# A change to a kernel

A Trainium2 kernel in raw Bass. Each change is traced through the code before it is run; then its result is given, and at the end why.

## The inputs

From the reference program:

~~~python
kernel_name = 'mk_macaron_d2_jaxref_r8_fcd4b0'
~~~

The reference program's inputs, by name, type and shape:

~~~text
L0_attn_x: float32 [16, 256, 128]
L0_attn_Wq: float32 [256, 128]
L0_attn_bq: float32 [256]
L0_attn_Wk: float32 [256, 128]
L0_attn_bk: float32 [256]
L0_attn_Wv: float32 [128, 128]
L0_attn_bv: float32 [128]
L0_attn_Wo: float32 [128, 128]
L0_attn_bo: float32 [128]
L0_attn_head_norm_w: float32 [16, 8]
L0_attn_lq1: float32 [16, 8]
L0_attn_lk1: float32 [16, 8]
L0_attn_lq2: float32 [16, 8]
L0_attn_lk2: float32 [16, 8]
L0_ffn_router_w: float32 [8, 128]
L0_ffn_experts_bias: float32 [8]
L0_ffn_w1: float32 [8, 128, 256]
L0_ffn_w3: float32 [8, 128, 256]
L0_ffn_w2: float32 [8, 256, 128]
L0_ffn_sw1: float32 [1, 128, 256]
L0_ffn_sw3: float32 [1, 128, 256]
L0_ffn_sw2: float32 [1, 256, 128]
L1_attn_q_w: float32 [128, 128]
L1_attn_k_w: float32 [128, 128]
L1_attn_v_w: float32 [128, 128]
L1_attn_o_w: float32 [128, 128]
L1_attn_cs_w1: float32 [32, 128]
L1_attn_cs_b1: float32 [32]
L1_attn_cs_w2: float32 [16, 32]
L1_attn_cs_b2: float32 [16]
L1_attn_decay_params: float32 [16, 8]
L1_ffn_ln_gamma: float32 [128]
L1_ffn_ln_beta: float32 [128]
L1_ffn_fc1_q: int32 [128, 512]
L1_ffn_fc1_scales: float32 [1, 512]
L1_ffn_fc1_bias: float32 [512]
L1_ffn_fc2_q: int32 [512, 128]
L1_ffn_fc2_scales: float32 [4, 128]
L1_ffn_fc2_bias: float32 [128]
~~~

## The kernel

This version passes the check below. Parts that the changes do not touch are left out, as marked.

~~~python
from contextlib import ExitStack
import numpy as np
import concourse.bass as bass
from concourse import mybir
F32 = mybir.dt.float32
F32R = mybir.dt.float32r
F16 = mybir.dt.float16
BF16 = mybir.dt.bfloat16
I32 = mybir.dt.int32
ALU = mybir.AluOpType
ACT = mybir.ActivationFunctionType
AX = mybir.AxisListType
P = 128
TG = 4
GN = TG * P
# ... lines 16 to 18 left out
SLOT = 256
SLOTS = 39
ROW = 2 * P + 4
# ... lines 22 to 26 left out
        self.engine, self.sem, self.n = engine, sem, 0
# ... lines 28 to 32 left out
class Names:
# ... lines 34 to 40 left out
    def sem(self, name):
        sem = self.nc.alloc_semaphore(f"{self.prefix}_{name}")
        self.sems.append(sem)
        return sem
    def sb(self, name, shape, dt):
        return self.ctx.enter_context(self.nc.sbuf_tensor(f"{self.prefix}_{name}", shape, dt))
    def ps(self, name, shape, dt):
        return self.ctx.enter_context(self.nc.psum_tensor(f"{self.prefix}_{name}", shape, dt))
# ... lines 49 to 55 left out
        self.engine, self.sem, self.per_round = engine, sem, per_round
    def begin(self, g):
        self.g, self.k = g, 0
    def __call__(self, instruction, apart=None):
# ... lines 60 to 68 left out
class ExpertWeights:
    def __init__(self, nc, ctx, w, tiles):
        self.w = w
        D, E = w["router_T"].shape
        NE, H = E + 1, w["w1"].shape[2]
        NC = H // P
        nm = Names(nc, ctx, "exp")
        self.up_hi = nm.sb("up_hi", [P, NE, 2, H], F16)
        self.up_lo = nm.sb("up_lo", [P, NE, 2, H], F16)
        self.down_hi = nm.sb("down_hi", [P, NE, NC, P], F16)
        self.down_lo = nm.sb("down_lo", [P, NE, NC, P], F16)
# ... lines 80 to 98 left out
        self.before = nm.sb("before", [P, P], F32)
# ... lines 100 to 102 left out
        self.xs = nc.dram_tensor("exp_xs", [rows, ROW], F16, kind="Internal").ap()
# ... lines 104 to 106 left out
    def load_consts(self, sp):
        w, E = self.w, self.region.shape[1]
        sp.dma_start(self.router[:], w["router_T"]).then_inc(self.consts_in, 16)
        sp.dma_start(self.rbias[:], w["router_bias"].broadcast_to([P, E])).then_inc(self.consts_in, 16)
        sp.dma_start(self.before[:], w["earlier"]).then_inc(self.consts_in, 16)
        sp.dma_start(self.region[:], w["region"].broadcast_to([P, E])).then_inc(self.consts_in, 16)
        sp.dma_start(self.slot_row[:], w["slot_row"].broadcast_to([P, SLOTS])).then_inc(self.consts_in, 16)
# ... lines 114 to 116 left out
def sorted_moe(nc, tag, x, ident, neghalf, made, ew, first_layer, fetched_here, x_in=None, later=None, deq=None, ahead=0):
# ... lines 118 to 120 left out
    H = ew.up_hi.shape[3]
    NC = H // P
    NT = x.shape[1] - TG
    NG = NT // TG
# ... lines 125 to 133 left out
    def tiles_of(b):
        return slice(BATCHES[b][0] * TG, BATCHES[b][1] * TG)
# ... lines 136 to 145 left out
    with ExitStack() as ctx:
        nm = Names(nc, ctx, tag)
        if first_layer:
            up = nm.sb("up", [P, NE, 2, H], F32)
            down = nm.sb("down", [P, NE, NC, P], F32)
# ... lines 151 to 201 left out
        if deq:
            w1 = nm.sb("w1", list(deq.hi1.shape), F32)
            w1g = nm.sb("w1g", list(deq.hi1.shape), F32)
# ... lines 205 to 268 left out
        def _(sp):
            if first_layer:
# ... lines 271 to 274 left out
                sp.dma_start(down[:, 0:E], w["w2"].rearrange("e (c p) d -> p e c d", p=P)).then_inc(down_in, 16)
                sp.dma_start(down[:, E], w["sw2"][0].rearrange("(c p) d -> p c d", p=P)).then_inc(down_in, 16)
            if later:
                later.load(sp)
            if first_layer:
                sp.wait_ge(zeroed, 2)
                spare = ew.xs[E * REGION:E * REGION + P * PAD]
                sp.dma_start(spare.rearrange("(p r) d -> p (r d)", p=P), ew.zeros[:]).then_inc(spare_in, 16)
            def fetch_rows(s):
# ... lines 284 to 287 left out
                sp.dma_start(xg[:, s % XR], ew.xs[bass.ds(row, SLOT)].rearrange("(j p) d -> p j d", p=P)).then_inc(row_in[s % XR], 16)
# ... lines 289 to 301 left out
        def _(pool):
# ... lines 303 to 306 left out
            def scatter(g):
# ... lines 308 to 311 left out
                for t in range(g * TG, (g + 1) * TG):
                    for k in range(2):
                        nc.gpsimd.indirect_dma_start(
                            out=ew.xs, out_offset=bass.IndirectOffsetOnAxis(ap=rows[:, k, t:t + 1], axis=0),
                            in_=xh_of(g)[:, t - g * TG], in_offset=None).then_inc(scattered, 16)
            def pads():
                pool.wait_ge(pads_ready, 1)
                for k, unit in enumerate((PAD, 1)):
                    nc.gpsimd.indirect_dma_start(
                        out=ew.xs.rearrange("(n r) d -> n (r d)", r=unit),
# ... lines 322 to 349 left out
        def _(a):
# ... lines 351 to 370 left out
            def shared_act(g):
                for c in range(NC):
                    n = g * NC + c
# ... lines 374 to 377 left out
            def shared_high(g):
                for c in range(NC):
                    n = g * NC + c
                    a.wait_ge(s_h, n + 1)
                    if n >= HR:
                        a.wait_ge(s_done, (n - HR) // NC + 1)
# ... lines 384 to 436 left out
        def _(dve):
            step = Steps(dve, dve_own, 0)
            step.begin(0)
            def statistics(g):
# ... lines 441 to 444 left out
                step(last, made)
                for t in range(g * TG, (g + 1) * TG):
                    last = nc.vector.bn_aggr(mv[:, t], stats[:, t])
                step(last)
                nc.vector.tensor_scalar(var[:, g * TG:(g + 1) * TG], mv[:, g * TG:(g + 1) * TG, 1], LN_EPS, None,
                                        ALU.add).then_inc(var_ready, 1)
            def shift_of(g):
                dve.wait_ge(rstd_ready, g - ahead + 1)
                tiles = slice(g * TG, (g + 1) * TG)
                nc.vector.scalar_tensor_tensor(shift[:, tiles], mv[:, tiles, 0], -1.0, rstd[:, tiles], ALU.mult,
                                               ALU.mult).then_inc(shift_ready, 1)
            def low(g):
                dve.wait_ge(xn_hi, g - ahead + 1)
                rows_of = xh_of(g)
                nc.vector.tensor_tensor(rows_of[:, :, P:2 * P], xn[:, g % 2], rows_of[:, :, 0:P], ALU.subtract).then_inc(xn_lo, 1)
            def first_of_equals(k, values, b):
                n = size_of(b)
                flat = "p t e -> p (t e)"
                step(nc.vector.tensor_reduce(top[:, k, 0:n], values[:, 0:n], op=ALU.max, axis=AX.X))
                step(nc.vector.tensor_tensor(equal[:, 0:n], values[:, 0:n], top[:, k, 0:n].unsqueeze(2).broadcast_to([P, n, E]), ALU.is_equal))
                step(nc.vector.tensor_tensor_scan(count[:, 0:n].rearrange(flat), going[:, 0:n].rearrange(flat), equal[:, 0:n].rearrange(flat),
                                                  0.0, ALU.mult, ALU.add))
                step(nc.vector.scalar_tensor_tensor(chosen[:, k, 0:n], count[:, 0:n], 1.0, equal[:, 0:n], ALU.is_equal, ALU.mult))
            def route(b):
                n, tiles = size_of(b), tiles_of(b)
                dve.wait_ge(logits_in_psum, BATCHES[b][1] - ahead)
                step(nc.vector.tensor_tensor(logits[:, 0:n], r_ps[:, tiles], ew.rbias[:].unsqueeze(1).broadcast_to([P, n, E]), ALU.add))
                first_of_equals(0, logits, b)
                step(nc.vector.scalar_tensor_tensor(rest[:, 0:n], chosen[:, 0, 0:n], LAST, logits[:, 0:n], ALU.mult, ALU.add))
                first_of_equals(1, rest, b)
                nc.vector.tensor_tensor(either[:, b, 0:n], chosen[:, 0, 0:n], chosen[:, 1, 0:n], ALU.add).then_inc(either_ready, 1)
                nc.vector.tensor_tensor(gap[:, tiles], top[:, 0, 0:n], top[:, 1, 0:n], ALU.subtract).then_inc(gap_ready, 1)
                step(nc.vector.tensor_tensor(rest[:, 0:n], chosen[:, 0, 0:n], ew.region[:].unsqueeze(1).broadcast_to([P, n, E]), ALU.mult))
                words = xh_of(BATCHES[b][0], n // TG)[:, :, 2 * P:].bitcast(F32)
                nc.vector.tensor_reduce(words[:, :, 0], rest[:, 0:n], op=ALU.add, axis=AX.X)
            def place_rows(b):
                n, tiles = size_of(b), tiles_of(b)
                dve.wait_ge(ranks_in_psum, b + 1)
                step(nc.vector.tensor_tensor(base[:, 0:n], c_ps[:, b % 2, 0:n], run[:].unsqueeze(1).broadcast_to([P, n, E]), ALU.add))
                nc.vector.tensor_tensor(placed[:, :, 0:n], chosen[:, :, 0:n], base[:, 0:n].unsqueeze(1).broadcast_to([P, 2, n, E]), ALU.mult)
                step(nc.vector.tensor_tensor(run[:], run[:], c_ps[:, b % 2, n], ALU.add))
                with nc.allow_low_precision(reason="whole numbers below 2**24"):
                    nc.vector.tensor_reduce(rows[:, :, tiles], placed[:, :, 0:n], op=ALU.add, axis=AX.X).then_inc(rows_ready, 1)
            def make_pads():
                step(nc.vector.tensor_tensor(ends[:], run[:], ew.pad_of[:, 0:E], ALU.mult))
                step(nc.vector.tensor_reduce(end[:], ends[:], op=ALU.add, axis=AX.X))
                place, spare = ew.pad_of[:, E:E + 1], ew.pad_of[:, E + 1:E + 2]
                nc.vector.tensor_tensor(one_row[:], end[:], place, ALU.add)
                step(nc.vector.tensor_scalar(end_up[:], end[:], float(PAD - 1), None, ALU.add))
                step(nc.vector.tensor_scalar(end_up[:], end_up[:], PAD.bit_length() - 1, None, ALU.logical_shift_right))
                nc.vector.tensor_tensor(pad_rows[:, 0:1], end_up[:], place, ALU.add)
                nc.vector.tensor_tensor(to_spare[:], spare, one_row[:], ALU.subtract)
                step(nc.vector.tensor_scalar(covered[:], end_up[:], float(PAD), None, ALU.mult))
                step(nc.vector.tensor_tensor(covered[:], one_row[:], covered[:], ALU.is_ge))
                step(nc.vector.tensor_tensor(to_spare[:], to_spare[:], covered[:], ALU.mult))
                nc.vector.tensor_tensor(pad_rows[:, 1:2], one_row[:], to_spare[:], ALU.add).then_inc(pads_ready, 1)
            def make_tables():
                slot_no = ew.slot_row[:].unsqueeze(2).broadcast_to([P, SLOTS, E])
                step(nc.vector.tensor_tensor(n_of[:], run[:], ew.region[:], ALU.subtract))
                nslots = NT * P // SLOT
                step(nc.vector.tensor_tensor(filled[:], n_of[:].unsqueeze(2).broadcast_to([P, E, nslots]),
                                             ew.slot_row[:, 0:nslots].unsqueeze(1).broadcast_to([P, E, nslots]), ALU.is_gt))
                step(nc.vector.tensor_reduce(slots_of[:], filled[:], op=ALU.add, axis=AX.X))
                step(nc.vector.tensor_scalar(slots_of[:], slots_of[:], float(SLOT), None, ALU.mult))
                nc.vector.tensor_scalar(jump[:], slots_of[:], -1.0, float(REGION), ALU.mult, ALU.add)
                step(nc.vector.tensor_tensor_scan(upto[:], all_one[:], slots_of[:], 0.0, ALU.mult, ALU.add))
                step(nc.vector.tensor_tensor(passed[:], slot_no, upto[:].unsqueeze(1).broadcast_to([P, SLOTS, E]), ALU.is_ge))
                with nc.allow_low_precision(reason="whole numbers below 2**24"):
                    nc.vector.tensor_reduce(expert_tab[:], passed[:], op=ALU.add, axis=AX.X)
                step(nc.vector.tensor_tensor(moved[:], passed[:], jump[:].unsqueeze(1).broadcast_to([P, SLOTS, E]), ALU.mult))
                step(nc.vector.tensor_reduce(slot_at[:], moved[:], op=ALU.add, axis=AX.X))
                step(nc.vector.tensor_tensor(slot_at[:], slot_at[:], ew.slot_row[:], ALU.add))
                step(nc.vector.tensor_scalar(own_region[:], expert_tab[:], float(REGION), None, ALU.mult))
                nc.vector.tensor_copy(row_tab[:], slot_at[:]).then_inc(tables_ready, 1)
            def gates():
                dve.wait_ge(tgap_ready, 1)
                nc.vector.tensor_scalar(gate[:, 0, 0:NT], tgap[:], 0.25, 0.25, ALU.mult, ALU.add)
                step(nc.vector.tensor_scalar(gate[:, 1, 0:NT], tgap[:], -0.25, 0.25, ALU.mult, ALU.add))
            def split_low(e, n):
                dve.wait_ge(up_hi_done, n + 1)
                nc.vector.tensor_tensor(ew.up_lo[:, e], up[:, e], ew.up_hi[:, e], ALU.subtract).then_inc(up_split, 1)
            def split_down(part):
                dve.wait_ge(down_in, 32)
                step(nc.vector.tensor_copy(ew.down_hi[:, part], down[:, part]))
                nc.vector.tensor_tensor(ew.down_lo[:, part], down[:, part], ew.down_hi[:, part], ALU.subtract).then_inc(down_split, 1)
            def shared_h(g):
                for c in range(NC):
                    n = g * NC + c
# ... lines 533 to 536 left out
                    nc.vector.tensor_tensor(h[:, c], act[:, c], u_ps[:, c], ALU.mult).then_inc(s_h, 1)
            def shared_low(g):
                for c in range(NC):
                    n = g * NC + c
                    dve.wait_ge(s_hi, n + 1)
                    if n >= HR:
                        dve.wait_ge(s_done, (n - HR) // NC + 1)
                    nc.vector.tensor_tensor(h_lo[:, n % HR], h[:, c], h_hi[:, n % HR], ALU.subtract).then_inc(s_lo, 1)
            def shared_add(g):
# ... lines 546 to 551 stand in the diff
                nc.vector.scalar_tensor_tensor(w1[:], q1[:], -128.0, s1[:], ALU.add, ALU.mult).then_inc(w1_ready, 1)
                dve.wait_ge(w1_ready, 1)
                nc.vector.tensor_scalar(w1g[:], w1[:], cols[:, 0:1], None, ALU.mult).then_inc(deq_own, 1)
# ... lines 555 to 561 stand in the diff
                nc.vector.tensor_tensor(deq.lo1[:], w1g[:], deq.hi1[:].bitcast(F32), ALU.subtract)
            def keep_gT(s):
                dve.wait_ge(gT_in_psum, s + 1)
                if s >= 2:
                    dve.wait_ge(u_ready, s - 1)
                nc.vector.tensor_copy(xgT[:, s % 2].rearrange("p a n -> p (a n)"), t_ps[:, s % 2, 0:2 * SLOT]).then_inc(gT_ready, 1)
            def address(s):
                words = xg[:, s % XR, :, 2 * P:].bitcast(F32)
                step(nc.vector.scalar_tensor_tensor(place[:, s % 2], words[:, :, 0], own_region[:, s:s + 1], words[:, :, 1],
                                                    ALU.not_equal, ALU.add))
                nc.vector.tensor_tensor(dest[:, s], place[:, s % 2], ew.own_row[:, s], ALU.min).then_inc(dest_ready, 1)
            def slot_low(s):
# ... lines 574 to 576 left out
                nc.vector.tensor_tensor(h_lo[:, s % HR], h[:, s % 2], h_hi[:, s % HR], ALU.subtract).then_inc(lo_ready, 1)
# ... lines 578 to 610 left out
            if first_layer:
# ... lines 612 to 614 left out
                nc.vector.tensor_copy(pad_words[:, :, P + 1], ew.pad_of[:, E + 2:E + 3].broadcast_to([P, PAD])).then_inc(zeroed, 1)
                nc.vector.tensor_copy(ew.earlier[:], ew.before[:])
                nc.vector.tensor_copy(ew.ident_h[:], ident[:])
                step(nc.vector.tensor_copy(ew.router_hi[:], ew.router[:]))
                nc.vector.tensor_tensor(ew.router_lo[:], ew.router[:], ew.router_hi[:], ALU.subtract).then_inc(router_split, 1)
# ... lines 620 to 626 left out
            for g in range(0 if ahead else NG + 3):
# ... lines 628 to 648 left out
                if first_layer and g == 1:
                    split_down(slice(E, NE))
                if first_layer and g == NG:
                    split_down(slice(0, E))
            if deq:
# ... lines 654 to 682 left out
        def _(pe):
# ... lines 684 to 692 left out
            def router_product(g):
# ... lines 694 to 696 left out
                for t in range(TG):
                    cols = slice(t * P, (t + 1) * P)
                    out = r_ps[:, g * TG + t]
                    parts = [(0, ew.router_hi), (0, ew.router_lo), (1, ew.router_hi)]
                    for i, (part, r) in enumerate(parts):
                        last = nc.tensor.matmul(out, xT[:, g, part, cols], r[:], start=(i == 0), stop=(i == 2))
                last.then_inc(logits_in_psum, 1)
            def ranks(b):
# ... lines 705 to 709 left out
                nc.tensor.matmul(c_ps[:, b % 2, 0:n + 1].rearrange(flat), ew.earlier[:], either[:, b, 0:n + 1].rearrange(flat),
                                 start=True, stop=False, skip_group_check=True)
                for d in range(1, n + 1):
                    last = nc.tensor.matmul(c_ps[:, b % 2, d:n + 1].rearrange(flat), ew.ones[:], either[:, b, 0:n + 1 - d].rearrange(flat),
                                            start=False, stop=(d == n), skip_group_check=True)
                last.then_inc(ranks_in_psum, 1)
            def shared_up(g):
                for c in range(NC):
                    n = g * NC + c
                    for which, ps, done in ((0, g_ps, s_g), (1, u_ps, s_u)):
                        if n >= 2:
                            pe.wait_ge(s_act if which == 0 else s_h, n - 1)
                        cols = slice(c * P, (c + 1) * P)
                        for i, (wt, part) in enumerate(((ew.up_hi, 0), (ew.up_hi, 1), (ew.up_lo, 0))):
                            last = nc.tensor.matmul(ps[:, c], wt[:, E, which, cols], xT[:, g, part], start=(i == 0), stop=(i == 2))
                        last.then_inc(done, 1)
            def shared_down(g):
                pe.wait_ge(s_lo, (g + 1) * NC)
                if g >= 1:
                    pe.wait_ge(s_added, g)
                for t in range(TG):
                    n = 0
                    cols = slice(t * P, (t + 1) * P)
                    for c in range(NC):
                        k = (g * NC + c) % HR
                        for hp, wp in ((h_hi, ew.down_hi), (h_hi, ew.down_lo), (h_lo, ew.down_hi)):
                            last = nc.tensor.matmul(o_ps[:, 0, cols], hp[:, k, cols], wp[:, E, c],
                                                    start=(n == 0), stop=(n == 3 * NC - 1))
# ... lines 738 to 751 left out
            def expert_up(s):
                e = experts[s]
                pe.wait_ge(gT_ready, s + 1)
                for which, ps, done in ((0, g_ps, g_ready), (1, u_ps, u_ready)):
                    if s >= 2:
                        pe.wait_ge(act_ready if which == 0 else h_ready, s - 1)
                    for c in range(NC):
# ... lines 759 to 765 left out
            def expert_down(s):
# ... lines 767 to 770 left out
                for j in range(J):
                    n = 0
                    for c in range(NC):
                        cols = slice(c * SLOT + j * P, c * SLOT + (j + 1) * P)
                        for hp, wp in ((h_hi, ew.down_hi), (h_hi, ew.down_lo), (h_lo, ew.down_hi)):
                            rhs = wp[:, bass.ds(e, 1), c].rearrange("p a d -> p (a d)")
                            last = nc.tensor.matmul(o_ps[:, s % 2, j * P:(j + 1) * P], hp[:, s % HR, cols], rhs,
                                                    start=(n == 0), stop=(n == 3 * NC - 1))
# ... lines 779 to 814 left out
            if deq:
                pe.wait_ge(w1_ready, 1)
                for c in range(deq.NC):
                    last = nc.tensor.matmul(o_ps[:, 1, c:c + 1], w1[:, c * P:(c + 1) * P], later.cols[:, 1:2], start=True, stop=True)
# ... lines 819 to 831 left out
class DiffWeights:
    def __init__(self, nc, ctx, w):
        self.w = w
        nm = Names(nc, ctx, "later")
        D, QKV = w["wqkv"].shape
        HD = w["rope_cos"].shape[2]
# ... lines 838 to 847 left out
    def load(self, sp):
        w = self.w
        sp.dma_start(self.wqkv[:], w["wqkv"]).then_inc(self.diff_in, 16)
        sp.dma_start(self.qkv_bias[:], w["qkv_bias"].broadcast_to(self.qkv_bias.shape)).then_inc(self.diff_in, 16)
        sp.dma_start(self.diff_wo[:], w["wo_T"]).then_inc(self.diff_in, 16)
        sp.dma_start(self.wo_bias[:], w["wo_bias"].broadcast_to([P, P])).then_inc(self.diff_in, 16)
# ... lines 854 to 857 left out
        sp.dma_start(self.lam_in[:], w["lam"].unsqueeze(0).broadcast_to(self.lam_in.shape)).then_inc(self.diff_in, 16)
    DIFF_LOADS = 9 * 16
class LastWeights:
    def __init__(self, nc, ctx, w):
# ... lines 862 to 864 left out
        nm = Names(nc, ctx, "last")
# ... lines 866 to 869 left out
        self.cols = nm.sb("cols", [P, 2 + F // P], F32)
        self.bias2 = nm.sb("bias2", [P, P], F32)
# ... lines 872 to 879 left out
    def load(self, sp):
        w = self.w
        sp.dma_start(self.q1[:], w["fc1_q"]).then_inc(self.ffn_in, 16)
        sp.dma_start(self.s1[:], w["fc1_scales"].broadcast_to(self.s1.shape)).then_inc(self.ffn_in, 16)
        sp.dma_start(self.q2[:], w["fc2_q"].rearrange("(c p) d -> p c d", p=P)).then_inc(self.ffn_in, 16)
        sp.dma_start(self.s2[:], w["fc2_scales"].unsqueeze(0).broadcast_to(self.s2.shape)).then_inc(self.ffn_in, 16)
        sp.dma_start(self.cols[:], w["ffn1_cols"]).then_inc(self.ffn_in, 16)
        sp.dma_start(self.bias2[:], w["fc2_bias"].broadcast_to([P, P])).then_inc(self.ffn_in, 16)
# ... lines 888 to 893 left out
        sp.dma_start(self.lin_wo[:], w["wo_f"].rearrange("f p n -> p f n")).then_inc(self.lin_in, 16)
    FFN_LOADS, LIN_LOADS = 6 * 16, 7 * 16
class Dequantized:
    def __init__(self, nc, ctx, later):
        F = later.q1.shape[1]
        nm = Names(nc, ctx, "deq")
        self.NC = F // P
        self.hi1 = nm.sb("fc1_hi", [P, F], F32R)
# ... lines 902 to 908 stand in the diff
    YG = 4
    with ExitStack() as ctx:
        nm = Names(nc, ctx, tag)
        stats = nm.sb("stats", [P, TG, 6], F32)
        mv = nm.sb("mv", [P, 2, TG, 2], F32)
        var = nm.sb("var", [P, 2, TG], F32)
        r0 = nm.sb("r0", [P, 2, TG], F32)
        r1 = nm.sb("r1", [P, 2, TG], F32)
# ... lines 917 to 923 left out
        y = nm.sb("y", [P, 2, NC, GN], F32)
        if ew:
            yg = nm.sb("yg", [P, YG, TG, 2, P], F32)
        y_ps = nm.ps("y_ps", [P, NC, GN], F32)
        z_ps = nm.ps("z_ps", [P, 2, GN], F32)
# ... lines 929 to 936 left out
        r1_ready = nm.sem("r1_ready")
        r01_ready = nm.sem("r01_ready")
        hn_ready = nm.sem("hn_ready")
        hT_in_psum = nm.sem("hT_in_psum")
        hT_hi_ready = nm.sem("hT_hi_ready")
        hT_ready = nm.sem("hT_ready")
        y_in_psum = nm.sem("y_in_psum")
        y_ready = nm.sem("y_ready")
# ... lines 945 to 951 stand in the diff
        block = ctx.enter_context(nc.Block())
        @block.sync
        def _(sp):
            if ew:
                for g in range(ADDED, NG):
                    if g - ADDED >= YG:
                        sp.wait_ge(second_added, TG * (g - ADDED - YG + 1))
                    sp.dma_start(yg[:, g % YG], ew.results[:, g * TG:(g + 1) * TG]).then_inc(fetched[g % YG], 16)
            if out_tiles is None:
                return
            for g in range(NG):
                sp.wait_ge(z_added, g + 1)
                tiles = slice(g * TG, (g + 1) * TG)
                sp.dma_start(out_tiles[:, tiles], x[:, tiles]).then_inc(stored, 16)
            sp.wait_ge(stored, 16 * NG)
        @block.gpsimd
        def _(pool):
            def scale_0(g):
                pool.wait_ge(var_ready, g + 1)
                nc.gpsimd.tensor_tensor(r0[:, g % 2], var[:, g % 2], neghalf[:, 0:TG], ALU.pow).then_inc(r0_ready, 1)
# ... lines 972 to 993 stand in the diff
                a.wait_ge(hT_in_psum, g + 1)
                if g >= 2:
                    a.wait_ge(y_in_psum, (g - 1) * NC)
                nc.scalar.activation(hT_hi[:, g % 2], t_ps[:], ACT.Copy).then_inc(hT_hi_ready, 1)
            def silu(g, c):
                a.wait_ge(y_in_psum, g * NC + c + 1)
                if c == 0 and g >= 2:
                    a.wait_ge(z_ready, g - 1)
                nc.scalar.activation(y[:, g % 2, c], y_ps[:, c], ACT.Silu, bias=w.bias1[:, c:c + 1]).then_inc(y_ready, 1)
            def keep_x(g):
# ... lines 1004 to 1008 left out
                last.then_inc(x_kept, 1)
            high(0)
            keep_x(0)
            for g in range(NG):
                for c in range(NC):
# ... lines 1014 to 1019 left out
        def _(dve):
# ... lines 1021 to 1043 left out
            def scales(g):
# ... lines 1045 to 1047 left out
                if g >= 2:
                    dve.wait_ge(x_kept, g - 1)
# ... lines 1050 to 1058 left out
            def normalise(g):
                dve.wait_ge(r01_ready, g + 1)
                if g >= 1:
                    dve.wait_ge(hT_in_psum, g)
                for t in range(TG):
                    last = nc.vector.tensor_scalar(hn[:, t], x[:, g * TG + t], mv[:, g % 2, t, 0:1], r01[:, g % 2, t:t + 1],
                                                   ALU.subtract, ALU.mult)
                last.then_inc(hn_ready, 1)
            def low(g):
                dve.wait_ge(hT_hi_ready, g + 1)
# ... lines 1069 to 1075 stand in the diff
            statistics(0)
            add_results(1)
            scales(0)
            statistics(1)
            both_scales(0)
            normalise(0)
            scales(1)
            low(0)
# ... lines 1084 to 1104 left out
        def _(pe):
# ... lines 1106 to 1112 left out
            def up(g, c):
                if c == 0:
                    pe.wait_ge(hT_ready, g + 1)
                if g >= 1:
                    pe.wait_ge(y_ready, (g - 1) * NC + c + 1)
                parts = [(w.hi1, hT_hi), (w.hi1, hT_lo), (w.lo1, hT_hi)]
                for i, (wt, ht) in enumerate(parts):
                    last = nc.tensor.matmul(y_ps[:, c], wt[:, c * P:(c + 1) * P], ht[:, g % 2], start=(i == 0), stop=(i == 2))
                last.then_inc(y_in_psum, 1)
            def down(g):
# ... lines 1123 to 1132 stand in the diff
                for c in range(NC):
                    up(g, c)
                    if c == 1 and g + 1 < NG:
                        transpose_h(g + 1)
                if g >= 1:
                    down(g - 1)
            down(NG - 1)
def diff_attention(nc, tag, x, ident, neghalf, made, later, ew, routed):
    HEADS, HD = 16, 8
# ... lines 1142 to 1155 left out
    PACK = 32
    RMS_EPS = 1e-6
    with ExitStack() as ctx:
        nm = Names(nc, ctx, tag)
        qkv_bias, wo_bias, head_w, lam_in = later.qkv_bias, later.wo_bias, later.head_w, later.lam_in
        rope_cos, rope_sin = later.rope_cos, later.rope_sin
# ... lines 1162 to 1308 left out
        def _(sp):
            sp.wait_ge(packs_ready, 6)
            def turn(A, B, C, D, par):
# ... lines 1312 to 1315 left out
                for half in range(2):
# ... lines 1317 to 1319 left out
                    for r in range(4):
                        rows, ch = slice(32 * r, 32 * r + 32), slice(4 * half, 4 * half + 4)
# ... lines 1322 to 1333 left out
        def _(pool):
# ... lines 1335 to 1337 left out
            def rms_of(b, half, j):
                if j == 0:
                    pool.wait_ge(ms_ready, b * 2 + half + 1)
                heads = slice(8 * half, 8 * half + 8)
                nc.gpsimd.tensor_tensor(rms[:, j, heads], ms[:, j, heads], neghalf[:, 0:8], ALU.pow).then_inc(rms_ready, 1)
            def keep_v(b, par):
# ... lines 1344 to 1346 left out
                nc.gpsimd.tensor_tensor(v[:, par, :, :, 0:HD], v_new[:],
                                        branch[:].unsqueeze(1).unsqueeze(3).broadcast_to([P, 2, HEADS, HD]), ALU.mult).then_inc(v_ready, 1)
# ... lines 1349 to 1352 left out
            def scatter(g, i):
# ... lines 1354 to 1357 left out
                nc.gpsimd.indirect_dma_start(
                    out=ew.xs, out_offset=bass.IndirectOffsetOnAxis(ap=ew.rows[:, k, g * TG + t:g * TG + t + 1], axis=0),
                    in_=ew.xh[:, g % 2, t], in_offset=None).then_inc(scattered[g % 2], 16)
            def turn(A, B, C, D, par):
                norms, routes, sends, sends_on = groups(D)
                for u in range(STEPS):
# ... lines 1364 to 1376 left out
                    if A is not None:
                        if u == 14:
                            wait_apart(pool, pack_hi, A * 4 + 4, made)
                            nc.gpsimd.memset(q_pack[:, par, :, :, 3 * HD], 0.0)
                            for j in range(2):
                                last = nc.gpsimd.tensor_tensor(q_pack[:, par, j, :, HD:2 * HD], rot[:, j, 0:MAPS],
                                                               q_pack[:, par, j, :, 0:HD], ALU.subtract)
# ... lines 1384 to 1405 left out
        def _(a):
            def zeros(n):
                return neghalf[:, 0:1].broadcast_to([P, n])
# ... lines 1409 to 1417 left out
            def turn(A, B, C, D, par):
                norms, routes, sends, sends_on = groups(D)
                for u in range(STEPS):
# ... lines 1421 to 1453 left out
                    if A is not None:
# ... lines 1455 to 1469 left out
                        if u in (12, 13):
# ... lines 1471 to 1479 left out
                            src = rot[:, j, 0:MAPS].unsqueeze(2).broadcast_to([P, MAPS, 2, HD])
                            dst = q_pack[:, par, j].rearrange("p m (r d) -> p m r d", d=2 * HD)[:, :, :, 0:HD]
                            nc.scalar.activation(dst, src, ACT.Copy).then_inc(pack_hi, 1)
                            src = rot[:, j, MAPS:].unsqueeze(2).broadcast_to([P, MAPS, 2, HD])
# ... lines 1484 to 1507 left out
        def _(dve):
# ... lines 1509 to 1523 left out
            dve.wait_ge(later.diff_in, later.DIFF_LOADS)
            once(nc.vector.tensor_copy(wqkv_hi[:], later.wqkv[:]))
            nc.vector.tensor_tensor(wqkv_lo[:], later.wqkv[:], wqkv_hi[:].bitcast(F32), ALU.subtract)
            def prepare_bias():
# ... lines 1528 to 1531 left out
                nc.vector.tensor_tensor(bias_rows[LO:2 * LO], qkv_bias[LO:2 * LO], bias_rows[LO:2 * LO].bitcast(F32),
                                        ALU.subtract).then_inc(prepared, 1)
# ... lines 1534 to 1539 left out
            def prepare_branch():
                nc.vector.tensor_copy(ident_bf[:], ident[:])
                nc.vector.tensor_copy(mask[:], later.causal[:].unsqueeze(1).broadcast_to([P, 4, P]))
                nc.vector.tensor_scalar(wo[:], later.diff_wo[:], head_w[:, 0:1], 1.0 - LAMBDA_INIT, ALU.mult, ALU.mult)
                once(nc.vector.tensor_copy(wo_rows[:], wo_bias[0:2 * LO]))
                nc.vector.tensor_tensor(wo_rows[LO:2 * LO], wo_bias[LO:2 * LO], wo_rows[LO:2 * LO].bitcast(F32), ALU.subtract)
# ... lines 1546 to 1551 left out
                once(nc.vector.tensor_tensor(branch[:], lam_exp[:, 1], lam_exp[:, 0], ALU.subtract))
# ... lines 1553 to 1567 left out
            def weigh(b, half):
# ... lines 1569 to 1572 left out
                cols = m_ps[:].rearrange("p j (h w) -> p (j h) w", w=2 * PACK)[:, :, HD + 1:2 * PACK - HD - 1]
                om = cols.rearrange("p a (r c) -> p a r c", r=2)[:, :, :, 0:HD]
                nc.vector.tensor_tensor(weighted[:, half].rearrange("p j h r d -> p (j h) r d"), om,
                                        inv[:].rearrange("p j (h r) -> p (j h) r", r=2).unsqueeze(3).broadcast_to([P, HEADS, 2, HD]),
                                        ALU.mult).then_inc(o_weighted, 1)
            def combine(b, half):
                dve.wait_ge(o_weighted, b * 2 + half + 1)
                heads = slice(8 * half, 8 * half + 8)
# ... lines 1581 to 1586 left out
            def rotate(A, j):
# ... lines 1588 to 1596 left out
                nc.vector.tensor_tensor(cos, qk, rope_cos[:, j].unsqueeze(1).unsqueeze(1).broadcast_to([P, 2, MAPS, HD]), ALU.mult)
                for lo, hi in ((0, hf), (hf, 0)):
                    last = nc.vector.tensor_tensor(sin[:, :, :, lo:lo + hf], qk[:, :, :, hi:hi + hf],
                                                   rope_sin[:, j, lo:lo + hf].unsqueeze(1).unsqueeze(1).broadcast_to([P, 2, MAPS, hf]), ALU.mult)
# ... lines 1601 to 1603 left out
            def norm_part(g, u):
# ... lines 1605 to 1619 left out
                if u == 10:
                    dve.wait_ge(n_hi, g + 1)
                    nc.vector.tensor_copy(n_words[:, g % 2, :, 1], ew.pair_row[:, g * TG:(g + 1) * TG])
                    nc.vector.tensor_tensor(ew.xh[:, g % 2, :, P:2 * P], n_xn[:], ew.xh[:, g % 2, :, 0:P], ALU.subtract).then_inc(n_lo, 1)
# ... lines 1624 to 1626 left out
            def equals(k, values):
                own.settle()
                own.mark(nc.vector.tensor_tensor(equal[:], values[:], top[:, k].unsqueeze(2).broadcast_to([P, TG, E]), ALU.is_equal))
# ... lines 1630 to 1636 left out
            def route_part(g, u):
                tiles = slice(g * TG, (g + 1) * TG)
                if u == 3:
                    dve.wait_ge(logits_in_psum, g + 1)
                    last = nc.vector.tensor_tensor(logits[:], r_ps, ew.rbias[:].unsqueeze(1).broadcast_to([P, TG, E]), ALU.add)
# ... lines 1642 to 1658 left out
                if u == 12:
                    own.settle()
                    nc.vector.tensor_tensor(either[:, 0:TG], chosen[:, 0], chosen[:, 1], ALU.add).then_inc(either_ready, 1)
                    nc.vector.tensor_tensor(ew.gap[:, tiles], top[:, 0], top[:, 1], ALU.subtract)
                    own.mark(nc.vector.tensor_tensor(rest[:], chosen[:, 0], ew.region[:].unsqueeze(1).broadcast_to([P, TG, E]), ALU.mult))
                if u == 14:
                    dve.wait_ge(ranks_in_psum, g + 1)
                    own.mark(nc.vector.tensor_tensor(base[:], c_ps[:, 0:TG], ew.run[:].unsqueeze(1).broadcast_to([P, TG, E]), ALU.add))
# ... lines 1667 to 1669 left out
                if u == 15:
# ... lines 1671 to 1673 left out
                    own.mark(nc.vector.tensor_tensor(placed[:], chosen[:], base[:].unsqueeze(1).broadcast_to([P, 2, TG, E]), ALU.mult))
# ... lines 1675 to 1678 left out
            def turn(A, B, C, D, par):
                norms, routes, sends, sends_on = groups(D)
                for u in range(STEPS):
# ... lines 1682 to 1694 left out
                    if D is not None:
                        if u == 11:
                            dve.wait_ge(rms_ready, D * 4 + 4)
                            nc.vector.tensor_tensor(on[:].rearrange("p j h d -> p (j h) d"), o[:].rearrange("p j h d -> p (j h) d"),
                                                    rms[:].rearrange("p j h -> p (j h)").unsqueeze(2).broadcast_to([P, 2 * HEADS, HD]),
# ... lines 1700 to 1705 left out
                    if A is not None:
                        if u == 20:
                            statistics(A + 1)
                        if u == 0:
                            dve.wait_ge(rstd_ready, A + 1)
                            for j in range(2):
                                last = nc.vector.tensor_scalar(xn[:, j], x[:, A * 2 + j], mv[:, j, 0:1], rstd[:, j:j + 1],
                                                               ALU.subtract, ALU.mult)
# ... lines 1714 to 1716 left out
                        if u == 3:
                            dve.wait_ge(xT_hi_ready, A + 1)
                            nc.vector.tensor_tensor(xT_lo[:], m_ps[:, 0, 0:S], xT_hi[:].bitcast(F32),
                                                    ALU.subtract).then_inc(xT_ready, 1)
# ... lines 1721 to 1726 left out
                        if u == 14:
                            dve.wait_ge(pack_hi, A * 4 + 4)
                            for j in range(2):
                                last = nc.vector.tensor_tensor(k_pack[:, j, :, 2 * HD:3 * HD], rot[:, j, MAPS:],
                                                               k_pack[:, j, :, 0:HD], ALU.subtract)
                            last.then_inc(pack_lo, 1)
                    if D is not None:
# ... lines 1734 to 1737 left out
                        if u == 16:
                            dve.wait_ge(y_in_psum, D + 1)
                            xs = x[:, bass.ds(D * 2, 2)]
                            nc.vector.tensor_tensor(xs, xs, m_ps[:, 1, 0:S].rearrange("p (j d) -> p j d", d=P),
# ... lines 1742 to 1749 left out
        def _(pe):
            def scores(B, u, par):
# ... lines 1752 to 1762 left out
                if j:
                    nc.tensor.matmul(out.rearrange("p (m k) -> p m k", k=P)[:, 1::2], ident_bf[:], mask[:, 0:2], start=True, stop=False,
                                     skip_group_check=True)
                else:
                    nc.tensor.matmul(out, ident_bf[:], mask[:].rearrange("p a b -> p (a b)"), start=True, stop=False,
                                     skip_group_check=True)
                wd = 512 // n
                for i in range(n):
                    c, r = divmod(m0 + i, 4)
                    last = nc.tensor.matmul(out[:, i * wd:(i + 1) * wd], qT[:, par, c, j * P:(j + 1) * P],
                                            k_one[:, par, r, c, 0:wd], start=False, stop=True, skip_group_check=True)
# ... lines 1774 to 1789 left out
            def values(b, pair, par):
# ... lines 1791 to 1799 left out
                for part in ((1,) if key else (1, 0)):
                    for w in (u, u + 1):
                        _, m0, n = unit(w)
                        pr = prob[:, w % RING].rearrange("p (m q) -> p m q", m=n)
                        for i in range(n):
# ... lines 1805 to 1807 left out
                            last = nc.tensor.matmul(ot_ps[32 * r:32 * r + 32, c // 2, col:col + P],
                                                    v[:, par, key, (m0 + i) // 2], src,
                                                    start=bool(key) and c % 2 == 0, stop=not key, skip_group_check=True)
# ... lines 1811 to 1824 left out
            def router_product(g):
                pe.wait_ge(n_xT_ready, g + 1)
                for t in range(TG):
                    cols = slice(t * P, (t + 1) * P)
                    for i, (part, w) in enumerate(((0, ew.router_hi), (0, ew.router_lo), (1, ew.router_hi))):
                        last = nc.tensor.matmul(r_ps[:, t], ew.xT[:, g, part, cols], w[:], start=(i == 0), stop=(i == 2))
                last.then_inc(logits_in_psum, 1)
            def ranks(g):
                pe.wait_ge(either_ready, g + 1)
                flat = "p t e -> p (t e)"
                nc.tensor.matmul(c_ps.rearrange(flat), ew.earlier[:], either[:].rearrange(flat), start=True, stop=False, skip_group_check=True)
                for d in range(1, TG + 1):
                    last = nc.tensor.matmul(c_ps[:, d:].rearrange(flat), ew.ones[:], either[:, 0:TG + 1 - d].rearrange(flat),
                                            start=False, stop=(d == TG), skip_group_check=True)
# ... lines 1839 to 1977 left out
def linear_attention(nc, tag, x, ident, neghalf, made, later):
    NF = later.lin_wo.shape[1]
    CS = later.lin_c.shape[1]
    NG = x.shape[1] // TG - 1
# ... lines 1982 to 1987 left out
    with ExitStack() as ctx:
        nm = Names(nc, ctx, tag)
        w_in, c_in, wo, cs2, b1, rows = later.lin_w, later.lin_c, later.lin_wo, later.lin_cs2, later.lin_b1, later.lin_rows
# ... lines 1991 to 2080 left out
        def _(a):
            a.wait_ge(later.lin_in, later.LIN_LOADS)
# ... lines 2083 to 2140 left out
        def _(dve):
# ... lines 2142 to 2157 left out
            def low(g, b):
                dve.wait_ge(xT_hi_ready, g + 1)
                nc.vector.tensor_tensor(xT_lo[:, b], tkq_ps[:], xT_hi[:, b].bitcast(F32), ALU.subtract).then_inc(xT_ready, 1)
# ... lines 2161 to 2167 left out
            dve.wait_ge(later.lin_in, later.LIN_LOADS)
            once(nc.vector.tensor_copy(w_hi[:], w_in[:]))
            once(nc.vector.tensor_tensor(w_lo[:], w_in[:], w_hi[:].bitcast(F32), ALU.subtract))
            once(nc.vector.tensor_copy(c_hi[:], c_in[:]))
            once(nc.vector.tensor_tensor(c_lo[:], c_in[:], c_hi[:].bitcast(F32), ALU.subtract))
# ... lines 2173 to 2198 left out
            def add_out(g, b):
                dve.wait_ge(y_used, (g + 1) * NF)
                xs = x[:, bass.ds(g * TG, TG)].rearrange("p t d -> p (t d)")
                nc.vector.tensor_tensor(xs, xs, o_ps[:, b], ALU.add).then_inc(x_added, 1)
# ... lines 2203 to 2224 left out
        def _(pe):
# ... lines 2226 to 2252 left out
            def output(g, b, f):
# ... lines 2254 to 2256 left out
                for t in range(TG):
                    last = nc.tensor.matmul(o_ps[:, b, t * P:(t + 1) * P], y[:, f % RING, t * P:(t + 1) * P], wo[:, f],
                                            start=(f == 0 and t == 0), stop=(f == NF - 1), skip_group_check=True)
# ... lines 2260 to 2285 left out
def build(nc, phases, x_d, const, ins, out_d):
    T = x_d.shape[0] * x_d.shape[1] // P
    NG = T // TG
    with ExitStack() as ctx:
        nm = Names(nc, ctx, "all")
# ... lines 2291 to 2297 left out
        later = DiffWeights(nc, ctx, ins)
        experts = ExpertWeights(nc, ctx, ins, T)
        x_in = [nm.sem(f"x_in{q}") for q in range(4)]
        with nc.Block() as block:
            @block.sync
            def _(sp):
                sp.dma_start(ident[:], const["ident"]).then_inc(experts.consts_in, 16)
                for q in range(4):
                    tiles = slice(q * T // 4, (q + 1) * T // 4)
# ... lines 2307 to 2324 left out
        last = LastWeights(nc, ctx, ins)
# ... lines 2326 to 2393 left out
def program(nc, arrays, phases="abcdef"):
    ins = {k: nc.dram_tensor(f"in_{k}", v.shape, mybir.dt.from_np(v.dtype), kind="ExternalInput").ap()
# ... lines 2396 to 2406 left out
~~~

## The check

Each version is built for the chip and then run in the instruction-level simulator with its race detector on. The run must end, and the outputs must be finite and agree with the reference within bounds. A version can fail by a data race, a semaphore race, a deadlock, NaN or inf, wrong values, a read of memory that it has not written, or a refusal by the build. The simulator fills memory that was never written with NaN and refuses most reads of bytes that still belong to an earlier tile.

## Change 1, to the kernel above

~~~diff
--- before.py
+++ after.py
@@ -546,6 +546,16 @@
                 dve.wait_ge(s_done, g + 1)
                 xs = x[:, g * TG:(g + 1) * TG].rearrange("p t d -> p (t d)")
                 nc.vector.scalar_tensor_tensor(xs, o_ps[:, 0], 0.5, xs, ALU.mult, ALU.add).then_inc(s_added, 1)
+            def split_bias():
+                deq_sum = [slice(32 * i, 32 * i + 32) for i in range(4)]
+                nc.vector.memset(deq.share[:], 1.0 / 32)
+                nc.vector.memset(deq.share[deq_sum[3]], 0.0)
+                step(nc.vector.tensor_copy(deq.bias2[:], later.bias2[:]))
+                step(nc.vector.tensor_tensor(deq.left[:, 0], later.bias2[:], deq.bias2[:], ALU.subtract))
+                step(nc.vector.tensor_copy(deq.bias2[deq_sum[1]], deq.left[deq_sum[1], 0]))
+                step(nc.vector.tensor_copy(deq.bias2[deq_sum[2]], deq.left[deq_sum[2], 0]))
+                step(nc.vector.tensor_tensor(deq.left[deq_sum[2], 1], deq.left[deq_sum[2], 0], deq.bias2[deq_sum[2]], ALU.subtract))
+                step(nc.vector.tensor_copy(deq.bias2[deq_sum[2]], deq.left[deq_sum[2], 1]))
             def dequantize():
                 q1, q2, s1, s2, cols = later.q1, later.q2, later.s1, later.s2, later.cols
                 dve.wait_ge(later.ffn_in, later.FFN_LOADS)
@@ -555,7 +565,7 @@
                 nc.vector.scalar_tensor_tensor(deq.w2[:], q2[:], -128.0, s2[:], ALU.add, ALU.mult)
                 dve.wait_ge(deq_own, 1)
                 nc.vector.tensor_copy(deq.hi1[:], w1g[:]).then_inc(deq_own, 1)
-                nc.vector.tensor_scalar(later.bias2[:], later.bias2[:], 0.25, None, ALU.mult)
+                split_bias()
                 dve.wait_ge(bias1_in_psum, 1)
                 nc.vector.tensor_tensor(deq.bias1[:], o_ps[:, 1, 0:deq.NC], cols[:, 2:2 + deq.NC], ALU.add).then_inc(bias1_ready, 1)
                 dve.wait_ge(deq_own, 2)
@@ -902,7 +912,9 @@
         self.lo1 = nm.sb("fc1_lo", [P, F], F32R)
         self.w2 = nm.sb("w2", [P, self.NC, P], F32)
         self.bias1 = nm.sb("bias1", [P, self.NC], F32)
-        self.bias2 = later.bias2
+        self.bias2 = nm.sb("bias2", [P, P], BF16)
+        self.share = nm.sb("share", [P, P], BF16)
+        self.left = nm.sb("left", [P, 2, P], F32)
 def quantized_ffn(nc, tag, x, ident, neghalf, made, w, out_tiles=None, stored=None, ew=None):
     NC = w.NC
     NG = x.shape[1] // TG - 1
@@ -945,7 +957,6 @@
         z_ready = nm.sem("z_ready")
         z_added = nm.sem("z_added")
         x_kept = nm.sem("x_kept")
-        x_biased = nm.sem("x_biased")
         fetched = [nm.sem(f"fetched{i}") for i in range(YG)]
         first_added = nm.sem("first_added")
         second_added = nm.sem("second_added")
@@ -972,22 +983,13 @@
             def scale_1(g):
                 pool.wait_ge(v1_ready, g + 1)
                 nc.gpsimd.tensor_tensor(r1[:, g % 2], v1[:], neghalf[:, 0:TG], ALU.pow).then_inc(r1_ready, 1)
-            def add_bias(g):
-                pool.wait_ge(x_kept, g + 1)
-                xs = x[:, g * TG:(g + 1) * TG]
-                nc.gpsimd.tensor_tensor(xs, xs, w.bias2[:].unsqueeze(1).broadcast_to([P, TG, P]),
-                                        ALU.add).then_inc(x_biased, 1)
             scale_0(0)
             scale_1(0)
             scale_0(1)
             scale_1(1)
-            add_bias(0)
-            for g in range(NG):
-                if g + 2 < NG:
-                    scale_0(g + 2)
-                    scale_1(g + 2)
-                if g + 1 < NG:
-                    add_bias(g + 1)
+            for g in range(2, NG):
+                scale_0(g)
+                scale_1(g)
         @block.scalar
         def _(a):
             def high(g):
@@ -1069,7 +1071,7 @@
                 nc.vector.tensor_tensor(hT_lo[:, g % 2], t_ps[:], hT_hi[:, g % 2].bitcast(F32), ALU.subtract).then_inc(hT_ready, 1)
             def add_z(g):
                 dve.wait_ge(z_ready, g + 1)
-                dve.wait_ge(x_biased, g + 1)
+                dve.wait_ge(x_kept, g + 1)
                 xs = x[:, g * TG:(g + 1) * TG].rearrange("p t d -> p (t d)")
                 nc.vector.scalar_tensor_tensor(xs, z_ps[:, g % 2], 0.25, xs, ALU.mult, ALU.add).then_inc(z_added, 1)
             add_results(0)
@@ -1123,10 +1125,13 @@
                 pe.wait_ge(y_ready, (g + 1) * NC)
                 if g >= 2:
                     pe.wait_ge(z_added, g - 1)
+                nc.tensor.matmul(z_ps[:, g % 2].rearrange("p (t d) -> p t d", d=P), w.share[:],
+                                 w.bias2[:].unsqueeze(1).broadcast_to([P, TG, P]), start=True, stop=False, skip_group_check=True)
                 for t in range(TG):
                     cols = slice(t * P, (t + 1) * P)
                     for c in range(NC):
-                        last = nc.tensor.matmul(z_ps[:, g % 2, cols], y[:, g % 2, c, cols], w.w2[:, c], start=(c == 0), stop=(c == NC - 1))
+                        last = nc.tensor.matmul(z_ps[:, g % 2, cols], y[:, g % 2, c, cols], w.w2[:, c],
+                                                start=False, stop=(c == NC - 1), skip_group_check=True)
                 last.then_inc(z_ready, 1)
             transpose_h(0)
             for g in range(NG):
~~~

### Trace

1. Hunks in order.
- Hunk 1 adds `split_bias` on the Vector queue. It writes `deq.share`, `deq.bias2` and `deq.left`, and reads `later.bias2`.
- Hunk 2 calls it in place of the 0.25 scaling of `later.bias2`.
- Hunk 3 makes `deq.bias2` and `deq.share` BF16 [128,128] and `deq.left` F32 [128,2,128].
- Hunk 4 drops the semaphore `x_biased`.
- Hunk 5 drops `add_bias` from the GpSimd queue, with its `x_kept` waits, leaving `scale_0`/`scale_1` for g = 2..NG-1.
- Hunk 6 makes `add_z` wait on `x_kept`.
- Hunk 7 puts a bias matmul with `start=True` ahead of the `w2` products in bank `z_ps[:, g % 2]`, and gives those `start=False`.

2. `split_bias` values. `deq_sum` holds rows 0-31, 32-63, 64-95 and 96-127.
- The first copy puts hi = bf16(b) on all rows, and `left[:, 0]` = b - hi.
- Rows 32-63 become mid = bf16(b - hi). Rows 64-95 also become mid, then `left[64:96, 1]` = b - hi - mid, then those rows become lo = bf16 of that.
- Rows 96-127 keep hi, but `share` is 0 there.
- The product is 32·(hi + mid + lo)/32, and 1/32 is exact in BF16. The sum is b to about 24 bits.
- `add_z` multiplies `z_ps` by 0.25, so x receives 0.25·b, which is what the removed scaling and `add_bias` gave. Values hold.

3. Ordering inside `split_bias`. Each read of `left` or `bias2` follows a `step(...)` on its producer. The overwrite of rows 64-95 comes after the stepped subtraction that read them. `later.bias2` was loaded under `ffn_in`, awaited in full at `dve.wait_ge(later.ffn_in, later.FFN_LOADS)`.

4. Do the two `share` memsets race? There is no step between `memset(deq.share[:], 1.0 / 32)` and `memset(deq.share[deq_sum[3]], 0.0)`, and they overlap on rows 96-127. The first output starts in quadrant 0, the second in quadrant 3. The Trainium skill's VectorE page models a Vector instruction whose output starts in another quadrant than the last output as held until every earlier one finishes. By that model the zeros land last. How the race detector treats the pair is not printed; a small risk stays.

5. Operand legality. Starts 32, 64 and 96 are quadrant starts. The only subtraction on a slice has both inputs at partition 64, so the two-quadrant hazard does not arise. Everything is in SBUF. The growth is 256 + 256 + 1024 = 1536 bytes per partition; the full total cannot be formed from the printed lines.

6. Who orders `share` and `bias2` before TensorE reads them? The reader is in `quantized_ffn`'s own block, the writer in the `sorted_moe` block. `deq.w2` is likewise written there and read by `down`; the block boundary, whose lines are not printed, stands between the writes and the reads of both. Under the name `w`, `w.share` and `w.bias2` are the fields of `Dequantized`.

7. PSUM accumulation.
- `z_ps[:, g % 2]` is 512 F32 = 2 KiB, one bank. The bias matmul writes 4 × 128 = 512 columns over 128 partitions.
- With `start=True` it clears the bank's bits, then sets every one; the later `start=False` products add. TensorE matmuls complete in program order.
- For g = 0 and 1 no previous reader exists. For g = 2, `pe.wait_ge(z_added, 1)` stands before the bias matmul and covers `add_z(0)`. For the last g the wait is `z_added >= NG-2`, covering the same bank's last reader.
- The moving operand is 128 × 512 with a zero step over TG, within the moving limit. This hunk closes.

8. `add_z(g)` now waits for `x_kept >= g + 1`, the value `add_bias(g)` itself waited for. Nothing else writes that group of x on GpSimd any more, so `add_z` still follows `keep_x(g)`. No printed wait on `x_biased` remains.

9. What else did the removed GpSimd waits order? Old queue: scales of 0 and 1; `add_bias(0)` with `x_kept >= 1`; `scale_0(2)`; `scale_1(2)`; `add_bias(1)` with `x_kept >= 2`; `scale_0(3)`; and so on. So `scale_0(g + 2)` always stood behind a wait for `x_kept >= g + 1`. It writes `r0[:, g % 2]`, the slot `scale_0(g)` filled. In the new queue `scale_0(2)` follows `scale_1(1)` with only `pool.wait_ge(var_ready, 3)`.

10. Who reads `r0[:, 0]` for group 0? The DVE scale functions; whether `keep_x` on ScalarE does is not seen. `hn` is (x - mean)·`r01`, and the second variance is of the once-normalised x, so the kept x depends on the first reciprocal root, `r0`. Lines 1004 to 1008 are left out, so the operand itself is not seen. The printed `if g >= 2: dve.wait_ge(x_kept, g - 1)` in `scales` shows that `keep_x(g - 2)` reads some two-slot buffer that must not be rewritten early.

11. Does `var_ready >= 3` imply `x_kept >= 1`? The `x_kept` wait sits in `scales(2)`. The prologue runs `statistics(1)`, `both_scales(0)`, `normalise(0)`, `scales(1)`, `low(0)`, so variance for a group precedes its `scales`, and `scale_0` must run before `scales` can use `r0`. `scales(2)`'s wait therefore comes too late to guard `scale_0(2)`. If `statistics` held the same wait, the one in `scales` would be redundant.

12. Could `low(0)` give the order? It waits `hT_hi_ready >= 1`, but ScalarE runs `high(0)` before `keep_x(0)`, so that count says nothing of `keep_x(0)`. `low(1)` would, yet the prologue pattern puts `statistics(2)` ahead of it; lines 1084 to 1104 are left out. `add_z(0)` would also order it, but it needs `z_ready` of group 0, a long way downstream.

13. Middle trip, g = 5: `scale_0(5)` rewrites `r0[:, 1]` on `var_ready >= 6`; the old queue had `x_kept >= 4` there. `scale_1(g)` is different: `v1_ready` comes from the scale functions, which the printed wait covers, so `r1` stays ordered.

14. Weighing. The arithmetic, accumulation, operands and `add_z` wait hold. What does not close on the printed lines is the write of `r0[:, g % 2]` by GpSimd against a read of that slot by `keep_x` two groups earlier, if ScalarE makes one: its printed order went away with `add_bias`. It would be met first at `scale_0(2)` against `keep_x(0)`. The unseen `keep_x` body and DVE loop leave doubt, and the `share` memsets add a little. The forecast is a data race on `r0`.

Verdict before the run: it fails with a data race (chance of passing: 42 in 100).

### Result

The version failed with a data race.

~~~text
RaceCondition: Single-core race (core 0)
WRITE(deq_share) without proper synchronization with prior op WRITE(deq_share) which is DVE instruction #1769, but this WRITE is only synchronized with DVE instructions through #1766.
Prior Instruction I-21481 : DVE Memset out=[dt.bfloat16@deq_share_set:[[128, 128], [1, 128]]] mode=Const constant=15616 
Current Instruction I-21482 : DVE Memset out=[dt.uint32@deq_share_set+6144:[[64, 32], [1, 64]]] mode=Const constant=0 
~~~

## Trying a fix

Step 4 names the pair: I-21481, DVE #1769, is the 1/32 memset (15616 in BF16); I-21482 zeros rows 96-127, synchronized only through #1766. The detector grants no quadrant hold between these two overlapping writes, so the first memset needs `step`. Step 9's lost `x_kept` order is restored too.

~~~diff
--- before.py
+++ after.py
@@ -549,5 +549,5 @@
             def split_bias():
                 deq_sum = [slice(32 * i, 32 * i + 32) for i in range(4)]
-                nc.vector.memset(deq.share[:], 1.0 / 32)
+                step(nc.vector.memset(deq.share[:], 1.0 / 32))
                 nc.vector.memset(deq.share[deq_sum[3]], 0.0)
                 step(nc.vector.tensor_copy(deq.bias2[:], later.bias2[:]))
@@ -989,4 +989,5 @@
             scale_1(1)
             for g in range(2, NG):
+                pool.wait_ge(x_kept, g - 1)
                 scale_0(g)
                 scale_1(g)
~~~

The step makes the second memset wait for the first, as the other steps of `split_bias` do. The wait `x_kept >= g - 1` is the count that `add_bias(g - 2)` had put before `scale_0(g)`, so it adds no cycle that the passing kernel lacked. Nothing grows in memory. The mixed BF16 and F32 accumulation and the unprinted block boundary leave a modest risk. Chance of passing: 88 in 100.

The patched version passed the check.

The run confirms that the step orders the overlapping memsets; the chip was not run. The added `x_kept` wait was not tested alone, and its need rests on left-out lines of `keep_x` and of the DVE loop. The message asks only for order between the two memsets, so the patch orders more than the reported fault needs. "The first memset needs `step`" is too strong: ending it at row 95 would also remove the overlap.

## Why change 1 failed

The rule comes from the message: two writes to the same bytes need synchronization even when both stand on the Vector queue. Before the change `deq.share` did not exist, so no such pair stood there.

On a chip the question stays open. The model on the Trainium skill's VectorE page, which no vendor document describes, would hold the second memset, whose output starts in quadrant 3 after one in quadrant 0.

The trace in hindsight. The verdict was right but rested on another cause. Step 14 decided it with "The forecast is a data race on `r0`"; the reported race is on `deq_share`. Step 4 found the exact pair, then leaned on the held-instruction model: "By that model the zeros land last" matches the page but is not the checker's rule.

Step 14's "the `share` memsets add a little" gives too little weight to what was the whole reported fault. Its doubt on `r0[:, g % 2]` is not shown by any run: the message does not name `r0`, and the patched version puts a wait there. Steps 10 to 13 rested in part on left-out lines of `keep_x` and the DVE loop.

To carry over. When a change adds a write to a buffer that another instruction on the same Vector queue also writes, next to it or not, intersect the bytes of the two, partitions and columns, and where they overlap look for a step or wait between them. A hold modelled for the chip does not count as synchronization for this race detector.
